# A change to a kernel

A Trainium2 kernel in raw Bass. Each change is traced through the code before it is run; then its result is given, and at the end why.

## The inputs

From the reference program:

~~~python
kernel_name = 'mk_cond_resid_d1_seqx_r2_bba3f0'
_drawn_inputs = setup_inputs
def setup_inputs(seed: int=0):
    np.random.seed(seed)
    _w = jnp.asarray
    def _rec_inputs():
        import jax
        import jax.numpy as jnp
        _rk = jax.random.key(seed)
        x = -0.000125 + 0.9999 * jax.random.normal(jax.random.fold_in(_rk, 1), (16, 512, 512), jnp.float32)
        _lenS = 512 - jax.random.randint(jax.random.fold_in(_rk, 7), (16,), 0, max(1, 512 // 4) + 1, jnp.int32)
        _lenS2 = 512 - jax.random.randint(jax.random.fold_in(_rk, 8), (16,), 0, max(1, 512 // 4) + 1, jnp.int32)
        cond_1024 = -0.00493535 + 1.00056 * jax.random.normal(jax.random.fold_in(_rk, 11), (16, 512), jnp.float32)
        return (x, cond_1024)
    x, cond_1024 = _rec_inputs()
    def _L0_cond_setup():
        import jax, jax.numpy as jnp
        import numpy as np
        import math
        N, T, D, H = (64, 256, 512, 512)
        key = jax.random.key(seed)
        k1, k2, k3, k4 = jax.random.split(key, 4)
        x = jax.random.normal(k1, (N, T, D), dtype=jnp.float32)
        h0 = jax.random.normal(k2, (N, H), dtype=jnp.float32)
        Wx = jax.random.normal(k3, (D, 4 * H), dtype=jnp.float32) / math.sqrt(D)
        Wh = jax.random.normal(k4, (H, 4 * H), dtype=jnp.float32) / math.sqrt(H)
        b = jnp.zeros((4 * H,), dtype=jnp.float32)
        return {'x': x, 'h0': h0, 'Wx': Wx, 'Wh': Wh, 'b': b}
    _L0_cond_all = _L0_cond_setup()
    _L0_cond_in = {k: v for k, v in _L0_cond_all.items() if k in ('Wx', 'Wh', 'b')}
    del _L0_cond_all
    return {'x': x, 'cond_1024': cond_1024, 'L0_cond_Wx': _L0_cond_in['Wx'], 'L0_cond_Wh': _L0_cond_in['Wh'], 'L0_cond_b': _L0_cond_in['b']}
def setup_inputs(seed=0):
    import zlib
    import numpy as np
    out = dict(_drawn_inputs(seed))
    spreads = {'L0_cond_b': (0.0, 0.1)}
    factors = {}
    for name, (base, spread) in spreads.items():
        noise = np.random.default_rng([zlib.crc32(name.encode()), seed]).standard_normal(out[name].shape)
        drawn = base * np.exp(spread * noise) if base else spread * noise
        out[name] = jnp.asarray(drawn.astype(out[name].dtype))
    for name, factor in factors.items():
        out[name] = (out[name] * factor).astype(out[name].dtype)
    return out
~~~

## The kernel

This version passes the check below.

~~~python
from contextlib import ExitStack
import concourse.bass as bass
from concourse import mybir
ALU = mybir.AluOpType
ACT = mybir.ActivationFunctionType
AX = mybir.AxisListType
F32 = mybir.dt.float32
F16 = mybir.dt.float16
BF16 = mybir.dt.bfloat16
I32 = mybir.dt.int32
TINY = 2.0 ** -60
H_SCALE = 2.0 ** 13
G, Q, C, B = 4, 4, 4, 16
NG = 2
CHUNK = 16
QUARTER = 4
QUARTERS = CHUNK // QUARTER
PE_LOW = 3
LATE_PAIRS = {0: 4, 5: 5, 6: 6, 9: 7}
GATE_ORDER = (3, 1, 0, 2)
def lstm_kernel(nc, x, h0, wx, wh, bias, out):
    P, T = out.shape[0], out.shape[1]
    F = C * B
    CHUNKS = T // CHUNK
    HALF = CHUNK // 2
    GL = 256
    assert P == 128 and T % CHUNK == 0 and CHUNKS >= 2 and x.shape[1] == T // 2
    with ExitStack() as ctx:
        def sb(name, shape, dt):
            return ctx.enter_context(nc.sbuf_tensor(name, shape, dt))
        def psum(name, shape, dt):
            return ctx.enter_context(nc.psum_tensor(name, shape, dt))
        def sem(name):
            return ctx.enter_context(nc.semaphore(name))
        w32 = {k: sb(f"{k}32", [128, C, NG * Q, GL], F32) for k in ("wx", "wh")}
        w_high = {k: sb(f"{k}_high", [128, C, NG * Q, GL], F16) for k in ("wx", "wh")}
        w_low = {k: sb(f"{k}_low", [128, C, NG * Q, GL], F16) for k in ("wx", "wh")}
        b_rows = sb("b_rows", [128, NG, GL], F32)
        h0_feat = sb("h0_feat", [128, C, B], F32)
        ones = sb("ones", [128, 128], F32)
        ones_16 = sb("ones_16", [128, 128], BF16)
        diagonal = sb("diagonal", [128, 128], I32)
        minus_unit = sb("minus_unit", [128, 128], F16)
        wx_units = [sb(f"wx_unit{k}", [128, 128], F32) for k in range(2)]
        w_tops = sb("w_tops", [128, 2, C], F32)
        tops = sb("tops", [128, 3], F32)
        bounds = sb("bounds", [128, 3], F32)
        exponents = sb("exponents", [128, 3], I32)
        scale_bits = sb("scale_bits", [128, 3], I32)
        inverse_bits = sb("inverse_bits", [128, 3], I32)
        wx_scale, wh_scale, h0_scale = (scale_bits[:, n:n + 1].bitcast(F32) for n in range(3))
        wx_inverse, wh_inverse = (inverse_bits[:, n:n + 1].bitcast(F32) for n in range(2))
        half_scale = sb("half_scale", [128, 2], F32)
        top_scale = sb("top_scale", [128, 1], F32)
        one_gate = sb("one_gate", [128, 1], F32)
        h0_cap = sb("h0_cap", [128, 1], F32)
        factors = sb("factors", [128, 2], F32)
        h0_scaling = sb("h0_scaling", [128, 1], F32)
        step_inverse = sb("step_inverse", [128, 2], F32)
        mask_base = sb("mask_base", [128, 2], F32)
        x_tops = sb("x_tops", [128, QUARTERS + 1], F32)
        x_top = sb("x_top", [128, 1], BF16)
        x_bound = sb("x_bound", [128, 1], F32)
        x_exponent = sb("x_exponent", [128, 1], I32)
        x_scale_bits = sb("x_scale_bits", [128, 1], I32)
        acc_scale = sb("acc_scale", [128, 1], F32)
        acc_inverse = sb("acc_inverse", [128, 1], I32)
        first_inverse = sb("first_inverse", [128, 2], F32)
        scales = [sb(f"scales{i}", [128, 2], F32) for i in range(2)]
        masks = [sb(f"masks{i}", [128, 2], F32) for i in range(2)]
        x_ring = [sb(f"x_ring{i}", [128, CHUNK // 2, 2 * F], F32) for i in range(2)]
        x_halves = sb("x_halves", [128, CHUNK // 2, C, 2, 2 * B], F16)
        step_mask = sb("step_mask", [128, 2], F32)
        out_ring = [sb(f"out_ring{i}", [128, HALF, F], F32) for i in range(2)]
        h_halves = [sb(f"h_halves{i}", [128, C, 3, B], F16) for i in range(2)]
        h_feat = [sb(f"h_feat{i}", [128, C, B], F32) for i in range(2)]
        turned = [sb(f"turned{n}", [128, 8, 2, B], F32) for n in range(NG)]
        o_preact = [sb(f"o_preact{n}", [128, 2, B], F32) for n in range(NG)]
        gates = [[sb(f"gates{p}{n}", [128, 5, 2 * B], F32) for n in range(NG)] for p in range(2)]
        products = [sb(f"products{n}", [128, 2, 2 * B], F32) for n in range(NG)]
        acc = [psum(f"acc{p}", [128, NG, 512], F32) for p in range(2)]
        x_accs = psum("x_accs", [128, 2, NG, GL], F32)
        x_acc = [x_accs[:, i] for i in range(2)]
        mailbox = [psum(f"mailbox{n}", [128, 512], F32) for n in range(NG)]
        preact = [mailbox[n][:, 0:96].rearrange("p (k b) -> p k b", b=B) for n in range(NG)]
        cell = [mailbox[n][:, 128:128 + 2 * B] for n in range(NG)]
        wx_sums = mailbox[0][:, 256:260]
        x_sums = mailbox[1][:, 256:257]
        wh_sums = mailbox[0][:, 260:264]
        spare = mailbox[1][:, 0:512]
        rooms = [acc[p][:].rearrange("p b (q g) -> p b q g", g=GL) for p in range(2)]
        rooms.append(x_accs[:].rearrange("p b n g -> p b n g"))
        room_of = (0, 1, 2, 0, 1, 0)
        room_free = (0, 0, 0, 1, 2, 4)
        cell_tanh = [mailbox[n][:, 480:480 + 2 * B] for n in range(NG)]
        w_loaded = {k: [sem(f"{k}_loaded{c}") for c in range(C)] for k in ("wx", "wh")}
        b_loaded = sem("b_loaded")
        h0_loaded = sem("h0_loaded")
        x_loaded = [sem(f"x_loaded{i}") for i in range(2)]
        out_free = [sem(f"out_free{i}") for i in range(2)]
        ones_ready = sem("ones_ready")
        zeroed = sem("zeroed")
        dve_setup = sem("dve_setup")
        tops_ready = sem("tops_ready")
        sums_ready = sem("sums_ready")
        wx_scale_ready = sem("wx_scale_ready")
        wh_scale_ready = sem("wh_scale_ready")
        wx_high_done = sem("wx_high_done")
        wh_high_done = sem("wh_high_done")
        wx_low_done = sem("wx_low_done")
        wx_last_high = sem("wx_last_high")
        wx_last_low = sem("wx_last_low")
        diagonal_ready = sem("diagonal_ready")
        minus_ready = sem("minus_ready")
        units_ready = sem("units_ready")
        low_placed = sem("low_placed")
        wh_low_done = sem("wh_low_done")
        b_ready = sem("b_ready")
        x_tops_done = sem("x_tops_done")
        x_top_ready = sem("x_top_ready")
        x_sum_ready = sem("x_sum_ready")
        x_scale_ready = sem("x_scale_ready")
        scale_step = sem("scale_step")
        x_high_ready = sem("x_high_ready")
        x_ready = sem("x_ready")
        bias_placed = sem("bias_placed")
        x_summed = sem("x_summed")
        acc_filled = sem("acc_filled")
        mask_cleared = sem("mask_cleared")
        mask_ready = sem("mask_ready")
        acc_ready = sem("acc_ready")
        turned_ready = sem("turned_ready")
        preact_ready = sem("preact_ready")
        gates_ready = sem("gates_ready")
        o_preact_ready = [sem(f"o_preact_ready{n}") for n in range(NG)]
        products_ready = sem("products_ready")
        cell_ready = sem("cell_ready")
        cell_kept = sem("cell_kept")
        h_parts_ready = [sem(f"h_parts_ready{n}") for n in range(NG)]
        h_high_ready = sem("h_high_ready")
        h_feat_ready = sem("h_feat_ready")
        h_ready = sem("h_ready")
        out_ready = sem("out_ready")
        block = ctx.enter_context(nc.Block())
        @block.sync
        def _(sp):
            for c in range(C):
                sp.dma_start(w32["wx"][:, c, 0:Q], wx[:, c, 0:Q]).then_inc(w_loaded["wx"][c], 16)
            sp.dma_start(x_ring[0][:], x[:, 0:CHUNK // 2, :]).then_inc(x_loaded[0], 16)
            for c in range(C):
                sp.dma_start(w32["wh"][:, c, 0:Q], wh[:, c, 0:Q]).then_inc(w_loaded["wh"][c], 16)
            sp.dma_start(x_ring[1][:], x[:, CHUNK // 2:CHUNK, :]).then_inc(x_loaded[1], 16)
            for first in range(0, T, QUARTER):
                chunk, at = divmod(first, CHUNK)
                half, slot = divmod(at, HALF)
                sp.wait_ge(out_ready, first + QUARTER)
                sp.dma_start(out[:, first:first + QUARTER, :], out_ring[half][:, slot:slot + QUARTER]).then_inc(out_free[half], 16)
                if chunk + 2 < CHUNKS:
                    ahead = first // 2 + CHUNK
                    sp.dma_start(x_ring[chunk % 2][:, at // 2:at // 2 + QUARTER // 2], x[:, ahead:ahead + QUARTER // 2, :])\
                        .then_inc(x_loaded[chunk % 2], 16)
            for half in range(2):
                sp.wait_ge(out_free[half], 32 * CHUNKS + 1)
        @block.gpsimd
        def _(pool):
            pool.memset(ones[:], 1.0).then_inc(ones_ready, 1)
            pool.memset(ones_16[:], 1.0).then_inc(ones_ready, 1)
            pool.iota(diagonal[:], [[1, 128]], base=0, channel_multiplier=-1).then_inc(diagonal_ready, 1)
            for p in range(2):
                pool.memset(h_halves[p][:], 0.0).then_inc(zeroed, 1)
                for n in range(NG):
                    pool.memset(gates[p][n][:], 0.0).then_inc(zeroed, 1)
            for half in range(2):
                pool.memset(out_ring[half][:], 0.0).then_inc(out_free[half], 1)
            for parity in range(2):
                pool.memset(step_mask[:, parity:parity + 1], parity).then_inc(mask_cleared, 1)
            pool.wait_ge(mask_cleared, 2)
            for j in range(Q):
                for parity in range(2):
                    pool.memset(step_mask[32 * j:32 * j + B, parity:parity + 1], 1 - parity).then_inc(mask_ready, 1)
            pool.wait_ge(mask_ready, 2 * Q)
            for half in range(2):
                pool.wait_ge(out_free[half], 1)
            pool.wait_ge(units_ready, 2)
            for cols, scale in ((slice(0, 64), scale_bits[:, 0:1].bitcast(F32)), (slice(64, GL), half_scale[:, 0:1])):
                pool.tensor_scalar(w_high["wx"][:, C - 1, :, cols], w32["wx"][:, C - 1, :, cols], scale, None, ALU.mult)\
                    .then_inc(wx_last_high, 1)
            for t in range(T):
                pool.wait_ge(turned_ready, NG * t + 1)
                pool.tensor_tensor(o_preact[0][:], turned[0][:, 6:8, 0, :], turned[0][:, 6:8, 1, :], ALU.add)\
                    .then_inc(o_preact_ready[0], 1)
        @block.scalar
        def _(act):
            for c in range(C):
                act.dma_start(w32["wx"][:, c, Q:], wx[:, c, Q:]).then_inc(w_loaded["wx"][c], 16)
            act.dma_start(h0_feat[:], h0).then_inc(h0_loaded, 16)
            for c in range(C):
                act.dma_start(w32["wh"][:, c, Q:], wh[:, c, Q:]).then_inc(w_loaded["wh"][c], 16)
            act.dma_start(b_rows[:], bias).then_inc(b_loaded, 16)
            act.wait_ge(ones_ready, 2)
            act.activation(one_gate[:], ones[:, 0:1], ACT.Sigmoid)
            def high_of_w(k, n, c, done):
                act.activation(w_high[k][:, c, :, 0:64], w32[k][:, c, :, 0:64], ACT.Copy, scale=scale_bits[:, n:n + 1].bitcast(F32))
                act.activation(w_high[k][:, c, :, 64:GL], w32[k][:, c, :, 64:GL], ACT.Copy, scale=half_scale[:, n:n + 1])\
                    .then_inc(done, 1)
            def high_of_x(chunk, q):
                two = slice(QUARTER // 2 * q, QUARTER // 2 * (q + 1))
                act.activation(x_halves[:, two, :, 0, :], x_ring[chunk % 2][:, two, :].rearrange("p t (c b) -> p t c b", b=2 * B),
                               ACT.Copy, scale=scales[chunk % 2][:, 0:1]).then_inc(x_high_ready, 1)
            first_rescale = [act.alloc_register(f"first_rescale{k}") for k in range(2)]
            rescale = [act.alloc_register(f"rescale{k}") for k in range(2)]
            b_scale = [act.alloc_register(f"b_scale{p}") for p in range(2)]
            def place_bias(pair):
                act.activation(x_acc[pair % 2], b_rows[:], ACT.Copy, scale=b_scale[2 * pair // CHUNK % 2]).then_inc(bias_placed, 1)
            def fill(t):
                mask = masks[t // CHUNK % 2] if t > 0 else step_mask
                act.activation(acc[t % 2][:, :, 0:GL], x_acc[t // 2 % 2], ACT.Copy, scale=mask[:, t % 2:t % 2 + 1])\
                    .then_inc(acc_filled, 1)
            def take_low(k):
                c, n = divmod(k, NG)
                act.wait_ge(low_placed, k + 1)
                act.activation(w_low["wx"][:, c, n * Q:(n + 1) * Q].rearrange("p (b q) g -> p b q g", q=2), rooms[room_of[k]], ACT.Copy)\
                    .then_inc(wx_low_done, 1)
            act.wait_ge(wx_scale_ready, 1)
            high_of_w("wx", 0, 0, wx_high_done)
            high_of_w("wx", 0, 1, wx_high_done)
            take_low(0)
            high_of_w("wx", 0, 2, wx_high_done)
            take_low(1)
            take_low(2)
            take_low(3)
            act.wait_ge(b_loaded, 16)
            act.activation(b_rows[:, :, 64:GL], b_rows[:, :, 64:GL], ACT.Copy, scale=0.5).then_inc(b_ready, 1)
            act.wait_ge(wh_scale_ready, 1)
            high_of_w("wh", 1, 0, wh_high_done)
            take_low(4)
            act.wait_ge(x_loaded[0], 16)
            act.wait_ge(x_scale_ready, 1)
            high_of_x(0, 0)
            act.wait_ge(zeroed, 6)
            act.activation(h_halves[1][:, :, 1, :], h0_feat[:], ACT.Copy, scale=h0_scaling[:]).then_inc(h_high_ready, NG)
            for k in range(2):
                act.reg_load(first_rescale[k], first_inverse[0:1, k:k + 1].bitcast(I32))
                act.reg_load(rescale[k], step_inverse[0:1, k:k + 1].bitcast(I32))
            act.reg_load(b_scale[0], scales[0][0:1, 1:2].bitcast(I32))
            take_low(5)
            act.wait_ge(b_ready, 1)
            act.wait_ge(wx_low_done, 3)
            place_bias(0)
            high_of_w("wh", 1, 1, wh_high_done)
            high_of_w("wh", 1, 2, wh_high_done)
            act.wait_ge(mask_ready, 2 * Q)
            act.wait_ge(x_summed, 1)
            act.wait_ge(wx_low_done, 2 * PE_LOW)
            fill(0)
            high_of_w("wh", 1, 3, wh_high_done)
            place_bias(1)
            high_of_x(0, 1)
            for t in range(T):
                par = t % 2
                chunk, at = divmod(t, CHUNK)
                if t % 2 == 1 and t + 3 < T:
                    act.wait_ge(acc_filled, t + 1)
                    place_bias((t + 3) // 2)
                if t + 1 < T:
                    if t % 2 == 1:
                        act.wait_ge(x_summed, (t + 1) // 2 + 1)
                    fill(t + 1)
                def three_gates(n):
                    act.wait_ge(preact_ready, NG * t + n + 1)
                    act.activation(gates[par][n][:, 1:4, :], preact[n].rearrange("p (g c) b -> p g (c b)", c=2), ACT.Tanh,
                                   scale=(rescale if t > 0 else first_rescale)[0]).then_inc(gates_ready, 1)
                def last_gate(n):
                    act.wait_ge(o_preact_ready[n], t + 1)
                    act.activation(gates[par][n][:, 4, :], o_preact[n][:].rearrange("p c b -> p (c b)"), ACT.Sigmoid,
                                   scale=(rescale if t > 0 else first_rescale)[1]).then_inc(h_parts_ready[n], 1)
                def tanh_of_cell(n):
                    act.wait_ge(cell_ready, NG * t + n + 1)
                    act.activation(cell_tanh[n], cell[n], ACT.Tanh, scale=0.5)\
                        .then_inc(h_parts_ready[n], 1)
                three_gates(0)
                last_gate(0)
                three_gates(1)
                tanh_of_cell(0)
                last_gate(1)
                tanh_of_cell(1)
                if chunk == 0 and at in (0, 1):
                    high_of_x(chunk, at + 2)
                if at in (12, 13, 14, 15) and chunk + 1 < CHUNKS:
                    if at == 12:
                        act.wait_ge(x_scale_ready, chunk + 2)
                        act.reg_load(b_scale[(chunk + 1) % 2], scales[(chunk + 1) % 2][0:1, 1:2].bitcast(I32))
                        act.wait_ge(x_loaded[(chunk + 1) % 2], 16 + 16 * QUARTERS * ((chunk + 1) // 2))
                    high_of_x(chunk + 1, at - 12)
        @block.tensor
        def _(pe):
            def keep_busy(times):
                for _ in range(times):
                    pe.matmul(spare[:, 0:128], ones_16[:], ones_16[:], start=True, stop=True, skip_group_check=True)
            pe.wait_ge(ones_ready, 2)
            pe.wait_ge(w_loaded["wx"][2], 32)
            keep_busy(38)
            pe.wait_ge(tops_ready, 1)
            pe.matmul(wx_sums[:, 0:1], ones[:], tops[:, 0:1], start=True, stop=True).then_inc(sums_ready, 1)
            keep_busy(10)
            def place_low(k):
                c, n = divmod(k, NG)
                room = rooms[room_of[k]]
                if room_free[k] > 0:
                    pe.wait_ge(wx_low_done, room_free[k])
                for unit, cols in enumerate((slice(0, 64), slice(64, GL))):
                    for b in range(2):
                        q = n * Q + 2 * b
                        pe.matmul(room[:, b, :, cols], wx_units[unit][:], w32["wx"][:, c, q:q + 2, cols], start=unit == 0, stop=False,
                                  skip_group_check=True)
                pe.wait_ge(wx_high_done, c + 1)
                for b in range(2):
                    q = n * Q + 2 * b
                    last = pe.matmul(room[:, b], minus_unit[:], w_high["wx"][:, c, q:q + 2], start=False, stop=True, skip_group_check=True)
                last.then_inc(low_placed, 1)
            pe.wait_ge(minus_ready, 1)
            pe.wait_ge(units_ready, 2)
            for k in range(3):
                place_low(k)
            pe.wait_ge(x_top_ready, 1)
            pe.matmul(x_sums, ones_16[:], x_top[:], start=True, stop=True).then_inc(x_sum_ready, 1)
            place_low(3)
            pe.wait_ge(tops_ready, 2)
            pe.matmul(wh_sums[:, 1:3], ones[:], tops[:, 1:3], start=True, stop=True).then_inc(sums_ready, 1)
            for k in range(4, 2 * PE_LOW):
                place_low(k)
            def input_part(pair, of):
                for c in of:
                    for half, w in ((0, w_high["wx"]), (1, w_high["wx"]), (0, w_low["wx"])):
                        for j in range(Q):
                            last = pe.matmul(x_acc[pair % 2][32 * j:32 * j + 32], x_halves[:, pair % (CHUNK // 2), c, half],
                                             w[:, c].rearrange("p (n q) g -> p q n g", q=Q)[:, j],
                                             start=False, stop=False, skip_group_check=True)
                return last
            def recurrent_low(par, n, of):
                for c in of:
                    for j in range(Q):
                        pe.matmul(acc[par][32 * j:32 * j + 32, n, 0:GL], h_halves[1 - par][:, c, 0:2], w_low["wh"][:, c, n * Q + j],
                                  start=False, stop=False, skip_group_check=True)
            def recurrent_high(par, n, of):
                for c in of:
                    for j in range(Q):
                        last = pe.matmul(acc[par][32 * j:32 * j + 32, n, 0:GL], h_halves[1 - par][:, c, 1:3], w_high["wh"][:, c, n * Q + j],
                                         start=False, stop=c == C - 1, skip_group_check=True)
                return last
            pe.wait_ge(scale_step, 1)
            keep_busy(12)
            pe.wait_ge(zeroed, 6)
            pe.wait_ge(x_ready, 1)
            pe.wait_ge(bias_placed, 1)
            pe.wait_ge(wx_low_done, 4)
            input_part(0, (0, 1))
            pe.wait_ge(wx_last_low, 1)
            input_part(0, (3,))
            pe.wait_ge(wx_low_done, 2 * PE_LOW)
            input_part(0, (2,)).then_inc(x_summed, 1)
            pe.wait_ge(acc_filled, 1)
            pe.wait_ge(h_ready, 3)
            for c in range(C):
                if c == C - 1:
                    pe.wait_ge(bias_placed, 2)
                    input_part(1, (0, 1))
                pe.wait_ge(wh_low_done, c + 1)
                recurrent_low(0, 0, (c,))
                first = recurrent_high(0, 0, (c,))
                recurrent_low(0, 1, (c,))
                second = recurrent_high(0, 1, (c,))
                if c == C - 1:
                    first.then_inc(acc_ready, 1)
                    second.then_inc(acc_ready, 1)
            for t in range(T):
                par = t % 2
                chunk, at = divmod(t, CHUNK)
                if t > 0:
                    pe.wait_ge(h_high_ready, NG * t + 1)
                    recurrent_low(par, 0, (0, 1))
                    recurrent_low(par, 1, (0, 1))
                    pe.wait_ge(h_ready, 3 * t + 1)
                    recurrent_high(par, 0, (0, 1))
                    pe.wait_ge(h_high_ready, NG * t + 2)
                    recurrent_low(par, 0, (2, 3))
                    pe.wait_ge(h_ready, 3 * t + 2)
                    recurrent_high(par, 0, (2,))
                    pe.wait_ge(h_ready, 3 * t + 3)
                    recurrent_high(par, 0, (3,)).then_inc(acc_ready, 1)
                    recurrent_high(par, 1, (0, 1))
                    recurrent_low(par, 1, (2, 3))
                    recurrent_high(par, 1, (2, 3)).then_inc(acc_ready, 1)
                if at == 6 and chunk + 1 < CHUNKS:
                    pe.wait_ge(x_top_ready, chunk + 2)
                    pe.matmul(x_sums, ones_16[:], x_top[:], start=True, stop=True).then_inc(x_sum_ready, 1)
                if t + 1 < T:
                    pair = (t + 3) // 2
                    if 2 * pair >= T:
                        pe.wait_ge(acc_filled, t + 2)
                    elif t % 2 == 1:
                        if t == 1:
                            pe.wait_ge(x_ready, 2)
                        if at == 13:
                            pe.wait_ge(x_ready, QUARTERS + CHUNK // 2 * chunk + 1)
                        pe.wait_ge(bias_placed, pair + 1)
                        input_part(pair, (0,))
                        pe.wait_ge(acc_filled, t + 2)
                        input_part(pair, (1,))
                    else:
                        input_part(pair, (2,))
                        pe.wait_ge(acc_filled, t + 2)
                        input_part(pair, (3,)).then_inc(x_summed, 1)
        @block.vector
        def _(dve):
            count = [0]
            def then(ins):
                count[0] += 1
                ins.then_inc(dve_setup, 1)
                dve.wait_ge(dve_setup, count[0])
            def search_w(k, n, c):
                dve.wait_ge(w_loaded[k][c], 32)
                dve.tensor_reduce(w_tops[:, n, c:c + 1], w32[k][:, c], AX.XY, ALU.max, apply_absolute_value=True)\
                    .then_inc(dve_setup, 1)
                count[0] += 1
            def scale_of(sums, a, b):
                then(dve.tensor_scalar(bounds[:, a:b], sums[:, a:b], TINY, None, ALU.max))
                then(dve.tensor_scalar(exponents[:, a:b], bounds[:, a:b].bitcast(I32), 0x7F800000, None, ALU.bitwise_and))
                dve.tensor_scalar(scale_bits[:, a:b], exponents[:, a:b], -1.0, float((127 + 14 + 127) << 23), ALU.mult, ALU.add)
                then(dve.tensor_scalar(inverse_bits[:, a:b], exponents[:, a:b], float(-(14 << 23)), None, ALU.add))
            def low_of_w(k, n, c, done):
                dve.scalar_tensor_tensor(w_low[k][:, c, :, 0:64], w32[k][:, c, :, 0:64], scale_bits[:, n:n + 1].bitcast(F32),
                                         w_high[k][:, c, :, 0:64], ALU.mult, ALU.subtract)
                dve.scalar_tensor_tensor(w_low[k][:, c, :, 64:GL], w32[k][:, c, :, 64:GL], half_scale[:, n:n + 1],
                                         w_high[k][:, c, :, 64:GL], ALU.mult, ALU.subtract).then_inc(done, 1)
            dve.wait_ge(diagonal_ready, 1)
            dve.tensor_scalar(minus_unit[:], diagonal[:], 0.0, -1.0, ALU.is_equal, ALU.mult).then_inc(minus_ready, 1)
            for c in range(C):
                search_w("wx", 0, c)
            dve.wait_ge(dve_setup, count[0])
            dve.tensor_reduce(tops[:, 0:1], w_tops[:, 0], AX.X, ALU.max).then_inc(tops_ready, 1)
            dve.wait_ge(x_loaded[0], 16)
            dve.tensor_reduce(x_tops[:, 0:1], x_ring[0][:, 0:CHUNK // 4], AX.XY, ALU.max, apply_absolute_value=True)\
                .then_inc(x_tops_done, 1)
            dve.wait_ge(sums_ready, 1)
            scale_of(wx_sums, 0, 1)
            dve.tensor_scalar(half_scale[:, 0:1], wx_scale, 0.5, None, ALU.mult).then_inc(wx_scale_ready, 1)
            dve.tensor_scalar(wx_units[0][:], diagonal[:], 0.0, wx_scale, ALU.is_equal, ALU.mult).then_inc(units_ready, 1)
            dve.wait_ge(wx_scale_ready, 1)
            dve.tensor_scalar(wx_units[1][:], diagonal[:], 0.0, half_scale[:, 0:1], ALU.is_equal, ALU.mult).then_inc(units_ready, 1)
            dve.tensor_reduce(x_tops[:, 1:2], x_ring[0][:, CHUNK // 4:], AX.XY, ALU.max, apply_absolute_value=True)\
                .then_inc(x_tops_done, 1)
            dve.wait_ge(h0_loaded, 16)
            then(dve.tensor_reduce(tops[:, 2:3], h0_feat[:], AX.XY, ALU.max, apply_absolute_value=True))
            dve.wait_ge(x_tops_done, 2)
            dve.tensor_reduce(x_top[:], x_tops[:, 0:2], AX.X, ALU.max).then_inc(x_top_ready, 1)
            for c in range(C):
                search_w("wh", 1, c)
            dve.wait_ge(dve_setup, count[0])
            dve.tensor_reduce(tops[:, 1:2], w_tops[:, 1], AX.X, ALU.max).then_inc(tops_ready, 1)
            def x_bound_of():
                dve.tensor_scalar(x_bound[:], x_sums, TINY, None, ALU.max).then_inc(scale_step, 1)
            def x_exponent_of(top):
                dve.tensor_scalar(x_exponent[:], top.bitcast(I32), 0x7F800000, None, ALU.bitwise_and).then_inc(scale_step, 1)
            def x_scale_of():
                dve.tensor_scalar(x_scale_bits[:], x_exponent[:], -1.0, float((127 + 14 + 127) << 23), ALU.mult, ALU.add)\
                    .then_inc(scale_step, 1)
            def acc_scale_of():
                dve.tensor_scalar(acc_scale[:], x_scale_bits[:].bitcast(F32), wx_scale, top_scale[:], ALU.mult, ALU.min)\
                    .then_inc(scale_step, 1)
            def scales_of(par):
                dve.tensor_scalar(scales[par][:], factors[:], acc_scale[:], None, ALU.mult).then_inc(scale_step, 1)
            def acc_inverse_of():
                dve.tensor_scalar(acc_inverse[:], acc_scale[:].bitcast(I32), -1.0, float(254 << 23), ALU.mult, ALU.add)\
                    .then_inc(scale_step, 1)
            def masks_of(par):
                dve.tensor_scalar(masks[par][:], mask_base[:], acc_inverse[:].bitcast(F32), None, ALU.mult).then_inc(x_scale_ready, 1)
            dve.wait_ge(x_sum_ready, 1)
            x_bound_of()
            dve.wait_ge(scale_step, 1)
            x_exponent_of(x_bound[:])
            dve.memset(x_tops[:, QUARTERS:], TINY / 128).then_inc(x_tops_done, 1)
            dve.wait_ge(scale_step, 2)
            x_scale_of()
            dve.tensor_copy(factors[:, 0:1], wx_inverse)
            dve.memset(factors[:, 1:2], 1.0)
            dve.wait_ge(sums_ready, 2)
            scale_of(wh_sums, 1, 3)
            dve.tensor_scalar(half_scale[:, 1:2], wh_scale, 0.5, None, ALU.mult).then_inc(wh_scale_ready, 1)
            dve.tensor_scalar(top_scale[:], wh_scale, H_SCALE, None, ALU.mult)
            dve.tensor_scalar(h0_cap[:], wh_scale, h0_scale, None, ALU.mult)
            dve.tensor_scalar(step_inverse[:, 0:1], wh_inverse, 1 / H_SCALE, None, ALU.mult)
            dve.tensor_scalar(step_inverse[:, 1:2], wh_inverse, 2 / H_SCALE, None, ALU.mult)
            dve.wait_ge(mask_ready, 2 * Q)
            then(dve.tensor_scalar(mask_base[:], step_mask[:], wh_scale, H_SCALE, ALU.mult, ALU.mult))
            dve.wait_ge(scale_step, 3)
            acc_scale_of()
            dve.wait_ge(scale_step, 4)
            then(dve.tensor_scalar(acc_scale[:], acc_scale[:], h0_cap[:], None, ALU.min))
            scales_of(0)
            acc_inverse_of()
            then(dve.tensor_scalar(h0_scaling[:], acc_scale[:], wh_inverse, None, ALU.mult))
            dve.wait_ge(scale_step, 6)
            dve.tensor_copy(first_inverse[:, 0:1], acc_inverse[:].bitcast(F32))
            then(dve.tensor_scalar(first_inverse[:, 1:2], acc_inverse[:].bitcast(F32), 2.0, None, ALU.mult))
            masks_of(0)
            dve.wait_ge(wx_last_high, 2)
            low_of_w("wx", 0, C - 1, wx_last_low)
            dve.wait_ge(h_high_ready, NG)
            dve.scalar_tensor_tensor(h_halves[1][:, :, 2, :], h0_feat[:], h0_scaling[:], h_halves[1][:, :, 1, :],
                                     ALU.mult, ALU.subtract).then_inc(h_ready, 3)
            def low_of_x(chunk, q):
                two = slice(QUARTER // 2 * q, QUARTER // 2 * (q + 1))
                halves = x_halves[:, two].rearrange("p t c s b -> p (t c) s b")
                dve.wait_ge(x_high_ready, QUARTERS * chunk + q + 1)
                dve.scalar_tensor_tensor(halves[:, :, 1, :], x_ring[chunk % 2][:, two, :].rearrange("p t (c b) -> p (t c) b", b=2 * B),
                                         scales[chunk % 2][:, 0:1], halves[:, :, 0, :], ALU.mult, ALU.subtract).then_inc(x_ready, 1)
            def low_of_x_pair(chunk, pair):
                halves = x_halves[:, pair]
                dve.wait_ge(x_high_ready, QUARTERS * chunk + pair // 2 + 1)
                dve.scalar_tensor_tensor(halves[:, :, 1, :], x_ring[chunk % 2][:, pair, :].rearrange("p (c b) -> p c b", b=2 * B),
                                         scales[chunk % 2][:, 0:1], halves[:, :, 0, :], ALU.mult, ALU.subtract).then_inc(x_ready, 1)
            low_of_x(0, 0)
            for c in range(C):
                dve.wait_ge(wh_high_done, c + 1)
                low_of_w("wh", 1, c, wh_low_done)
            for t in range(T):
                par = t % 2
                chunk, at = divmod(t, CHUNK)
                later = (chunk + 1) % 2
                nth = [NG * t + n + 1 for n in range(NG)]
                def turn(n):
                    dve.wait_ge(acc_ready, nth[n])
                    dve.transpose(turned[n][:].rearrange("p g s b -> p (g s b)"), acc[par][:, n, 0:GL]).then_inc(turned_ready, 1)
                def add_three(n):
                    dve.wait_ge(turned_ready, nth[n])
                    dve.tensor_tensor(preact[n], turned[n][:, 0:6, 0, :], turned[n][:, 0:6, 1, :], ALU.add)\
                        .then_inc(preact_ready, 1)
                def add_last(n):
                    dve.tensor_tensor(o_preact[n][:], turned[n][:, 6:8, 0, :], turned[n][:, 6:8, 1, :], ALU.add)\
                        .then_inc(o_preact_ready[n], 1)
                def gate_products(n):
                    dve.wait_ge(gates_ready, nth[n])
                    dve.scalar_tensor_tensor(products[n][:], gates[par][n][:, 2:4, :], 1.0, gates[par][n][:, 0:2, :],
                                             ALU.add, ALU.mult).then_inc(products_ready, 1)
                def new_cell(n):
                    dve.wait_ge(products_ready, nth[n])
                    dve.scalar_tensor_tensor(cell[n], products[n][:, 0, :], 0.5, products[n][:, 1, :],
                                             ALU.mult, ALU.add).then_inc(cell_ready, 1)
                def keep_cell(n):
                    dve.scalar_tensor_tensor(gates[1 - par][n][:, 0, :], products[n][:, 0, :], 0.5, products[n][:, 1, :],
                                             ALU.mult, ALU.add).then_inc(cell_kept, 1)
                def high_of_h(n):
                    og, ct = (k.rearrange("p (c b) -> p c b", b=B) for k in (gates[par][n][:, 4, :], cell_tanh[n]))
                    dve.wait_ge(h_parts_ready[n], 2 * (t + 1))
                    dve.scalar_tensor_tensor(h_halves[par][:, 2 * n:2 * n + 2, 1, :], og, H_SCALE, ct, ALU.mult, ALU.mult)\
                        .then_inc(h_high_ready, 1)
                def full_h(n):
                    og, ct = (k.rearrange("p (c b) -> p c b", b=B) for k in (gates[par][n][:, 4, :], cell_tanh[n]))
                    dve.scalar_tensor_tensor(h_feat[par][:, 2 * n:2 * n + 2, :], og, H_SCALE, ct, ALU.mult, ALU.mult)\
                        .then_inc(h_feat_ready, 1)
                def low_of_h(first, blocks, kept):
                    cs = slice(first, first + blocks)
                    dve.wait_ge(h_feat_ready, NG * t + kept)
                    dve.tensor_tensor(h_halves[par][:, cs, 2, :], h_feat[par][:, cs, :], h_halves[par][:, cs, 1, :], ALU.subtract)\
                        .then_inc(h_ready, 1)
                turn(0)
                add_three(0)
                turn(1)
                gate_products(0)
                if at == 6 and chunk + 1 < CHUNKS:
                    dve.wait_ge(x_sum_ready, chunk + 2)
                add_three(1)
                new_cell(0)
                add_last(1)
                gate_products(1)
                high_of_h(0)
                new_cell(1)
                full_h(0)
                keep_cell(0)
                low_of_h(0, 2, 1)
                high_of_h(1)
                full_h(1)
                keep_cell(1)
                low_of_h(2, 1, 2)
                low_of_h(3, 1, 2)
                dve.wait_ge(cell_kept, NG * (t + 1))
                half, slot = divmod(at, HALF)
                if slot == 0:
                    dve.wait_ge(out_free[half], 32 * chunk + 1)
                x_now = x_ring[chunk % 2][:, at // 2, :].rearrange("p (c s b) -> p c s b", s=2, b=B)[:, :, at % 2, :]
                dve.scalar_tensor_tensor(out_ring[half][:, slot, :].rearrange("p (c b) -> p c b", b=B), h_feat[par][:],
                                         1 / H_SCALE, x_now, ALU.mult, ALU.add).then_inc(out_ready, 1)
                if chunk == 0 and at in (0, 1, 2):
                    low_of_x(chunk, at + 1)
                if chunk > 0 and at in LATE_PAIRS:
                    low_of_x_pair(chunk, LATE_PAIRS[at])
                if chunk + 1 == CHUNKS:
                    continue
                if at in (1, 2, 3, 4):
                    if at == 1:
                        dve.wait_ge(x_loaded[later], 16 + 16 * QUARTERS * ((chunk + 1) // 2))
                    q = at - 1
                    dve.tensor_reduce(x_tops[:, q:q + 1], x_ring[later][:, QUARTER // 2 * q:QUARTER // 2 * (q + 1), :], AX.XY, ALU.max,
                                      apply_absolute_value=True).then_inc(x_tops_done, 1)
                elif at == 5:
                    dve.wait_ge(x_tops_done, QUARTERS * (chunk + 1) + 3)
                    dve.tensor_reduce(x_top[:], x_tops[:], AX.X, ALU.max).then_inc(x_top_ready, 1)
                elif at == 6:
                    x_exponent_of(x_sums)
                elif at == 7:
                    dve.wait_ge(scale_step, 5 * chunk + 7)
                    x_scale_of()
                elif at == 8:
                    dve.wait_ge(scale_step, 5 * chunk + 8)
                    acc_scale_of()
                elif at == 10:
                    dve.wait_ge(scale_step, 5 * chunk + 9)
                    scales_of(later)
                    acc_inverse_of()
                elif at == 11:
                    dve.wait_ge(scale_step, 5 * chunk + 11)
                    masks_of(later)
                elif at in (12, 13, 14, 15):
                    low_of_x_pair(chunk + 1, at - 12)
def kernel(**inputs):
    import numpy as np
    from concourse import bacc
    from concourse.bass_utils import run_bass_kernel_spmd
    nc = bacc.Bacc("TRN2", target_bir_lowering=False, num_devices=1)
    x = np.asarray(inputs["x"])
    T = x.shape[1]
    def features_first(a):
        return a.reshape(B, -1, Q, C, 32).transpose(2, 4, 1, 3, 0).reshape(128, -1, C * B)
    def weight_tiles(w):
        w = w.reshape(Q, C, 32, G, Q, NG, 2, 32)[:, :, :, GATE_ORDER]
        return w.transpose(0, 2, 1, 5, 4, 3, 6, 7).reshape(128, C, NG * Q, 256)
    def bias_rows(b):
        rows = b.reshape(G, Q, NG, 2, 32)[list(GATE_ORDER)].transpose(1, 2, 0, 3, 4).reshape(Q, 1, NG, 256)
        return rows.repeat(2 * B, axis=1).reshape(128, NG, 256)
    laid = {
        "x": features_first(x).reshape(128, T // 2, 2, C, B).transpose(0, 1, 3, 2, 4).reshape(128, T // 2, 2 * C * B),
        "h0": features_first(np.asarray(inputs["cond_1024"])[:, None]).reshape(128, C, B),
        "wx": weight_tiles(np.asarray(inputs["L0_cond_Wx"])),
        "wh": weight_tiles(np.asarray(inputs["L0_cond_Wh"])),
        "b": bias_rows(np.asarray(inputs["L0_cond_b"])),
    }
    arrays, args = {}, []
    for name, a in laid.items():
        a = np.ascontiguousarray(a)
        arrays[f"in_{name}"] = a
        args.append(nc.dram_tensor(f"in_{name}", a.shape, mybir.dt.from_np(a.dtype), kind="ExternalInput").ap())
    args.append(nc.dram_tensor("out_0", (128, T, C * B), F32, kind="ExternalOutput").ap())
    lstm_kernel(nc, *args)
    r = run_bass_kernel_spmd(nc, [arrays], core_ids=[0])
    y = np.asarray(r.results[0]["out_0"])
    return np.ascontiguousarray(y.reshape(Q, 32, T, C, B).transpose(4, 2, 0, 3, 1).reshape(B, T, Q * C * 32))
~~~

## The check

Each version is built for the chip and then run in the instruction-level simulator with its race detector on. The run must end, and the outputs must be finite and agree with the reference within bounds. A version can fail by a data race, a semaphore race, a deadlock, NaN or inf, wrong values, a read of memory that it has not written, or a refusal by the build. The simulator fills memory that was never written with NaN and refuses most reads of bytes that still belong to an earlier tile.

## Change 1, to the kernel above

~~~diff
--- before.py
+++ after.py
@@ -135,7 +135,7 @@
         o_preact_ready = [sem(f"o_preact_ready{n}") for n in range(NG)]
         products_ready = sem("products_ready")
         cell_ready = sem("cell_ready")
-        cell_kept = sem("cell_kept")
+        cell_kept = [sem(f"cell_kept{n}") for n in range(NG)]
         h_parts_ready = [sem(f"h_parts_ready{n}") for n in range(NG)]
         h_high_ready = sem("h_high_ready")
         h_feat_ready = sem("h_feat_ready")
@@ -278,12 +278,17 @@
                     act.wait_ge(cell_ready, NG * t + n + 1)
                     act.activation(cell_tanh[n], cell[n], ACT.Tanh, scale=0.5)\
                         .then_inc(h_parts_ready[n], 1)
+                def keep_cell(n):
+                    act.wait_ge(h_feat_ready, NG * t + n + 1)
+                    act.activation(gates[1 - par][n][:, 0, :], cell[n], ACT.Copy).then_inc(cell_kept[n], 1)
                 three_gates(0)
                 last_gate(0)
                 three_gates(1)
                 tanh_of_cell(0)
                 last_gate(1)
                 tanh_of_cell(1)
+                keep_cell(0)
+                keep_cell(1)
                 if chunk == 0 and at in (0, 1):
                     high_of_x(chunk, at + 2)
                 if at in (12, 13, 14, 15) and chunk + 1 < CHUNKS:
@@ -393,6 +398,7 @@
                     recurrent_high(par, 1, (2, 3)).then_inc(acc_ready, 1)
                 if at == 6 and chunk + 1 < CHUNKS:
                     pe.wait_ge(x_top_ready, chunk + 2)
+                    pe.wait_ge(cell_kept[1], t)
                     pe.matmul(x_sums, ones_16[:], x_top[:], start=True, stop=True).then_inc(x_sum_ready, 1)
                 if t + 1 < T:
                     pair = (t + 3) // 2
@@ -534,6 +540,8 @@
                     dve.transpose(turned[n][:].rearrange("p g s b -> p (g s b)"), acc[par][:, n, 0:GL]).then_inc(turned_ready, 1)
                 def add_three(n):
                     dve.wait_ge(turned_ready, nth[n])
+                    if t > 0:
+                        dve.wait_ge(cell_kept[n], t)
                     dve.tensor_tensor(preact[n], turned[n][:, 0:6, 0, :], turned[n][:, 0:6, 1, :], ALU.add)\
                         .then_inc(preact_ready, 1)
                 def add_last(n):
@@ -547,9 +555,6 @@
                     dve.wait_ge(products_ready, nth[n])
                     dve.scalar_tensor_tensor(cell[n], products[n][:, 0, :], 0.5, products[n][:, 1, :],
                                              ALU.mult, ALU.add).then_inc(cell_ready, 1)
-                def keep_cell(n):
-                    dve.scalar_tensor_tensor(gates[1 - par][n][:, 0, :], products[n][:, 0, :], 0.5, products[n][:, 1, :],
-                                             ALU.mult, ALU.add).then_inc(cell_kept, 1)
                 def high_of_h(n):
                     og, ct = (k.rearrange("p (c b) -> p c b", b=B) for k in (gates[par][n][:, 4, :], cell_tanh[n]))
                     dve.wait_ge(h_parts_ready[n], 2 * (t + 1))
@@ -577,14 +582,11 @@
                 high_of_h(0)
                 new_cell(1)
                 full_h(0)
-                keep_cell(0)
                 low_of_h(0, 2, 1)
                 high_of_h(1)
                 full_h(1)
-                keep_cell(1)
                 low_of_h(2, 1, 2)
                 low_of_h(3, 1, 2)
-                dve.wait_ge(cell_kept, NG * (t + 1))
                 half, slot = divmod(at, HALF)
                 if slot == 0:
                     dve.wait_ge(out_free[half], 32 * chunk + 1)
~~~

### Trace

1. The hunks in order.
   - `cell_kept` becomes two semaphores, one per group.
   - ACT gains `keep_cell(n)`. It waits on `h_feat_ready`, reads `cell[n]` (PSUM, `mailbox[n]` columns 128:160), writes `gates[1 - par][n][:, 0, :]` (SBUF) and increments `cell_kept[n]`. Both calls follow `tanh_of_cell(1)`.
   - PE gains `pe.wait_ge(cell_kept[1], t)` before the `x_sums` matmul (`mailbox[1]` column 256).
   - DVE `add_three` gains `dve.wait_ge(cell_kept[n], t)` for t > 0.
   - DVE loses its `keep_cell` definition, both calls, and `dve.wait_ge(cell_kept, NG * (t + 1))`.

2. Operands: ACT may read PSUM and write SBUF. Source and destination are both [128, 32] fp32, and Copy without scale keeps the value that `new_cell` wrote, the same expression the removed instruction computed. One extra semaphore is small. The values are unchanged.

3. Can ACT wait for ever? `keep_cell(0)` at t = 0 needs `h_feat_ready` 1 and `keep_cell(1)` needs 2. `full_h(0)` and `full_h(1)` supply them after `h_parts_ready[n]` reaches 2, from `last_gate` and `tanh_of_cell`, which ACT issues earlier. At t = 6 the thresholds are 13 and 14; at t = 511, 1023 and 1024. DVE needs nothing later from ACT before `full_h(1)`. PE at t = 6 needs `cell_kept[1]` at 6, from steps 0 to 5. No cycle forms.

4. Does the kept cell arrive before its reader? `gate_products(n)` at t + 1 reads `gates[par][n][:, 0:2, :]`. `add_three(n)` at t + 1 waits for `cell_kept[n] >= t + 1`, which is keeps 0 to t. At t = 0 the slot comes from the memset that `zeroed` covers. The write after read is also covered: the old slot's reader ran at t - 1, ahead of `cell_ready` for t, which ACT has met.

5. What did the removed DVE wait cover besides its own keep? The output instruction reads `h_feat[par]`, and `low_of_h(2, 1, 2)` already waits for `h_feat_ready` at 2t + 2. `products[n]` is next overwritten after `new_cell` has been proven complete through `cell_ready`, ACT's tanh and `h_parts_ready[n]`. Nothing is lost there.

6. PSUM banks next. The Trainium skill's PSUM page says two different engines on one bank and quadrant collide even at disjoint columns, and reads against reads are included. Each `mailbox[n]` is 512 fp32, exactly one bank, over all partitions.

7. For `mailbox[0]`: `full_h(0)` reads `cell_tanh[0]`, then increments `h_feat_ready`, and only then does ACT read `cell[0]`. The next DVE access is `add_three(0)` at t + 1, which waits for `cell_kept[0]`. That bank closes.

8. For `mailbox[1]` in an ordinary step: `full_h(1)` precedes ACT's read, and `add_three(1)` at t + 1 follows it through `cell_kept[1]`. PE's `x_sums` write at t = 6 follows the keeps of steps 0 to 5 by its new wait, and DVE's `add_three(1)` follows PE through `x_sum_ready`. These close too.

9. Is there another access to `mailbox[1]` at t = 6? At the end of the DVE body, `elif at == 6: x_exponent_of(x_sums)` reads column 256 of that bank. It comes after `full_h(1)` of step 6, the event that releases ACT's `keep_cell(1)` (`h_feat_ready` 14). ACT then reads columns 128:160.

10. Does any DVE wait between them order ACT's keep of step 6? `low_of_h` waits on DVE's own `h_feat_ready`. The `out_free` wait applies only when `slot == 0`, while at = 6 gives slot 6. `low_of_x_pair(chunk, 6)`, for chunk > 0, waits for `x_high_ready` from the preceding chunk. PE's wait reaches only keep 5. `cell_kept[1] >= 7` is first required by `add_three(1)` at t = 7, after the exponent read. In the other direction, ACT's keep waits for nothing from `x_exponent_of`. Formerly DVE did the keeping, so ACT's last access of the step was tanh, ordered by `h_parts_ready[1]`.

11. Thus at t = 6, 22 and so on through 31 chunks, a ScalarE read and a VectorE read of one bank are unordered. Their bytes are disjoint and neither writes PSUM, so the failure rests on the bank rule. The intervening DVE instructions may separate them in time, but no semaphore does.

12. Ranking: no deadlock, stale value or illegal operand was found. The forecast is a PSUM bank conflict at t = 6 between `keep_cell(1)` and `x_exponent_of(x_sums)`. The remaining doubt is whether the detector reports a read against a read.

Verdict before the run: it fails with a data race (chance of passing: 27 in 100).

### Result

The version failed with a data race.

~~~text
PsumBankConflict: PSUM bank conflict (core 0): Activation READ(mailbox1) and the earlier DVE READ(mailbox1) both use PSUM bank 7, partitions 0-31, and nothing orders them: the earlier instruction is DVE instruction #186 and engine Activation is only synchronized with DVE instructions through #182.
Prior Instruction I-60213 : DVE TensorScalarPtr out=[dt.int32@x_exponent_set:[[1, 128], [1, 1]]] in=[dt.int32@mailbox1_set+256:[[512, 128], [1, 1]], 2139095040] op0=AluOpType.bitwise_and reverse0=False op1=AluOpType.bypass reverse1=False apply_transpose=False is_tensor_scalar_addr=False is_scalar_tensor_tensor=False is_tensor_tensor_scan=False negate_second_output=False  update:S[scale_step]++1
Current Instruction I-1686 : ACT Activation wait:S[h_feat_ready]>=14 out=[dt.float32@gates11_set:[[160, 128], [1, 32]]] in=[dt.float32@mailbox1_set+128:[[512, 128], [1, 32]], 0, 1, 0] func=ActivationFunctionType.Copy  update:S[cell_kept1]++1
~~~

## Trying a fix

Steps 9 and 10 found it: DVE instruction #186 is `x_exponent_of(x_sums)` at t = 6, while ACT's `keep_cell(1)`, waiting for `h_feat_ready` 14, knows DVE only through #182, `full_h(1)`. DVE can await `cell_kept[1]` at t + 1 before its read; only this branch lacks it.

~~~diff
--- before.py
+++ after.py
@@ -610,4 +610,5 @@
                     dve.tensor_reduce(x_top[:], x_tops[:], AX.X, ALU.max).then_inc(x_top_ready, 1)
                 elif at == 6:
+                    dve.wait_ge(cell_kept[1], t + 1)
                     x_exponent_of(x_sums)
                 elif at == 7:
~~~

The seventh increment of `cell_kept[1]` follows ACT's read at t = 6, so the exponent read then follows it; ACT's next read of `mailbox[1]` waits for a later `preact_ready`. The keep needs only `h_feat_ready` 14, already supplied by DVE, so no cycle forms. No count of increments changes. The remaining risk is a conflict past step 6 that the stop hid, but the other bank handoffs are covered. Chance of passing: 91 in 100.

The patched version passed the check.

The run confirms that DVE's wait for `cell_kept[1]` at t + 1 cures the fault at step 6 and at each later exponent read; the patched version was not run on a chip. The whole change stays. Issuing `x_exponent_of(x_sums)` between `high_of_h(1)` and `full_h(1)` would be another place to mend, untested here.

## Why change 1 failed

The deciding rule is in the message and on the Trainium skill's PSUM page: two engines that access one bank and quadrant at the same time collide, reads against reads included, so a semaphore has to order them. In the passing kernel DVE did the keeping. ACT's last access to `mailbox[1]` in the step was `tanh_of_cell(1)`, which `h_parts_ready[1]` orders before the exponent read. Change 1 adds a later ACT read, `keep_cell(1)`, and no semaphore orders it against that exponent read.

On a chip, reads that overlap raise PSUM_COLLISION and can return wrong data; whether these two short reads would overlap is not run.

The trace in hindsight. The forecast was right. Steps 9 and 10 decided it, and the printed message names the pair of reads that they found. Step 12's doubt, "whether the detector reports a read against a read", is settled: it does.

To carry over. When a PSUM read moves from one engine to another, list every access by other engines to any column of that bank in the same 32-partition quadrants, reads included and occasional steps too, and find the semaphore that orders each against the moved read.
